# A change to a kernel

A Trainium2 kernel in Tile for eight cores. Each change is traced through the code before it is run; then its result is given, and at the end why.

## The inputs

From the reference program:

~~~python
kernel_name = 'mk_perceiver_d1_seqx_r2_55089e'
~~~

The reference program's inputs, by name, type and shape, before any split over the cores:

~~~text
x: bfloat16 [1, 512, 512]
ctx_1024: bfloat16 [1, 8192, 512]
L0_xattn_Wq: bfloat16 [512, 512]
L0_xattn_bq: bfloat16 [512]
L0_xattn_Wk: bfloat16 [512, 512]
L0_xattn_bk: bfloat16 [512]
L0_xattn_Wv: bfloat16 [512, 512]
L0_xattn_bv: bfloat16 [512]
L0_xattn_Wo: bfloat16 [512, 512]
L0_xattn_bo: bfloat16 [512]
L0_attn_W_qkv: bfloat16 [512, 1536]
L0_attn_qn_w: bfloat16 [512]
L0_attn_kn_w: bfloat16 [512]
L0_attn_W_out: bfloat16 [512, 512]
L0_attn_b_out: bfloat16 [512]
L0_ffn_Wr: bfloat16 [512, 8]
L0_ffn_router_bias: bfloat16 [8]
L0_ffn_Wg: bfloat16 [4, 512, 256]
L0_ffn_Wu: bfloat16 [4, 512, 256]
L0_ffn_Wd: bfloat16 [4, 256, 512]
L0_ffn_conv_w: bfloat16 [4, 1, 512]
L0_ffn_conv_b: bfloat16 [512]
~~~

## The kernel

This version passes the check below. Lines that stand in the diff are not repeated here, as marked.

~~~python
import math
import concourse.bass as bass
from concourse import mybir
from concourse.masks import make_identity
BF = mybir.dt.bfloat16
F32 = mybir.dt.float32
ALU = mybir.AluOpType
ACT = mybir.ActivationFunctionType
AX = mybir.AxisListType
ALL = ("core_a", "core_b", "hbm")
def input_shard_spec():
    return {
        "x": (None, ALL, None),
        "ctx_1024": (None, ALL, None),
        "L0_xattn_Wo": (ALL, None),
    }
def kernel(tc, ins, outs):
    nc = tc.nc
    V, S, G, T = nc.vector, nc.scalar, nc.gpsimd, nc.tensor
    out = outs[0][0]
    I = {k.replace("L0_", ""): (v[:] if len(v.shape) < 3 else v) for k, v in ins.items()}
    pid = nc.vector.partition_id()
    with (
        tc.sbuf_pool(name="w", bufs=1) as wp,
        tc.sbuf_pool(name="work", bufs=2) as kp,
        tc.psum_pool(name="ps", bufs=1) as pp,
    ):
        def big():
            return pp.tile([128, 2, 512], F32, name="big", tag="big", bufs=2)
        def med(shape, dt=F32):
            return pp.tile(shape, dt, name="med", tag="med", bufs=4)
        def W(shape, name, dt=BF):
            return wp.tile(shape, dt, name=name)
        def ld(eng, name, shape, src, dt=BF):
            t = W(shape, name, dt)
            eng.dma_start(out=t[:], in_=src)
            return t
        SP = nc.sync
        def after(dma, ins):
            tc.add_manual_dep(dma.ins, ins.ins.name,
                              mybir.DependencyInfo(mybir.DependencyClass.Sync, mybir.DependencyReason.DATA), reason="pace")
        xs = ld(SP, "xs", [64, 512], I["x"][0])
        wq = W([128, 4, 512], "wq")
        SP.dma_start(out=wq[:], in_=I["xattn_Wq"].rearrange("(p j) d -> p j d", j=4))
        bq = ld(S, "bq", [128, 4], I["xattn_bq"].rearrange("(p j) -> p j", j=4))
        wk = ld(SP, "wk", [128, 4, 512], I["xattn_Wk"].rearrange("(p j) d -> p j d", j=4))
        cx = W([128, 8, 512], "cx")
# ... lines 48 to 124 stand in the diff
        def transp64(src, name, strided, relu=False):
            ps = med([128, 4, 64], BF)
            sv = src[:].rearrange("t (p c) -> t c p", c=4) if strided else src[:].rearrange("t (c p) -> t c p", c=4)
            for c in range(4):
                T.transpose(ps[:, c, :], sv[:, c, :], ident[0:64, 0:64])
            r = W([128, 4, 64], name)
            if relu:
                V.tensor_scalar(out=r[:], in0=ps[:], scalar1=0.0, scalar2=None, op0=ALU.max)
# ... lines 133 to 139 stand in the diff
        ) as cc:
            sems = list(cc.sems)
            def bcast(dst, src, acq=None, **kw):
# ... lines 143 to 156 stand in the diff
                    T.matmul(ps[:, j, :], lhsT=wqT[:, c, j, :], rhs=xnT[:, c, :], start=c == 0, stop=c == 3)
            qpT = W([128, 4, 64], "qpT")
            V.tensor_tensor(out=qpT[:], in0=ps[:], in1=bq[:].unsqueeze(2).to_broadcast([128, 4, 64]), op=ALU.add)
            ps = med([128, 4, 64])
            for c in range(4):
                for j in range(4):
                    T.matmul(ps[:, c, :], lhsT=wk[:, j, c * 128:(c + 1) * 128], rhs=qpT[:, j, :], start=j == 0, stop=j == 3)
            qsT = W([128, 4, 64], "qsT")
            S.mul(qsT[:], ps[:], 1.0 / math.sqrt(32.0))
            bcast(qall[:], qsT[:], repeat="R p c a -> S p c R a")
            cxT = W([128, 4, 8, 128], "cxT")
            for j2 in range(4):
                ps = med([128, 2, 4, 128], BF)
                for jj in range(2):
# ... lines 171 to 178 stand in the diff
                wosv = wo[:].rearrange("t (p c) -> t c p", c=4)
                for j in range(4):
# ... lines 181 to 186 stand in the diff
                        T.matmul(ps[:, c, :], lhsT=wv[:, j, c * 128:(c + 1) * 128], rhs=woT[:, j, :], start=j == 0, stop=j == 3)
                for j in range(4):
# ... lines 189 to 219 stand in the diff
                V.tensor_reduce(out=nM[:], in_=mlr[t][:, :, 0], axis=AX.X, op=ALU.min)
                ew = kp.tile([128, 8], F32, name="ew")
# ... lines 222 to 360 stand in the diff
            bcast(halo[:, 1:9, :], hs[:].rearrange("p c a -> p (c a)"), repeat="R p f -> S p R f")
            hcv = W([128, 4, 67], "hcv")
            G.tensor_copy(hcv[:, :, 3:67], h2T[:])
# ... lines 364 to 436 stand in the diff
~~~

## The check

Each version is built for the chip and then run in the instruction-level simulator with its race detector on. The run must end, and the outputs must be finite and agree with the reference within bounds. A version can fail by a data race, a semaphore race, a deadlock, NaN or inf, wrong values, a read of memory that it has not written, or a refusal by the build. The simulator fills memory that was never written with NaN and refuses most reads of bytes that still belong to an earlier tile. Tile gives a tile its slot at its first write; tiles of one tag take their slots in the order in which the code first writes them, while other ready work may be reordered; a deadlock over slots is found when the kernel is built. The race detector takes semaphore waits and drains, with what follows from them, as order. Queue order serves between TensorE's matmuls and transposes, except in the row-tile case below; on another engine it does not order a compute instruction's write after an earlier compute instruction's read, whatever the distance. It also counts as data races, when nothing orders them, two engines on one PSUM bank and 32-partition quadrant, reads included; two matmuls from different row tiles of one tiling mode into one bank and quadrant; and two Pool instructions in which different Q7 cores both read or both write the same 16 partitions, the cores being counted from each operand's start partition. A wait on an engine's compute instruction covers its earlier compute instructions. Most reads of SBUF or PSUM bytes last written under another tensor's name are refused, padding included.

## Change 1, to the kernel above

~~~diff
--- before.py
+++ after.py
@@ -48,77 +48,86 @@
         csrc = I["ctx_1024"][0].rearrange("(p j) d -> p j d", j=8)
         SP.dma_start(out=cx[:, 0:4, :], in_=csrc[:, 0:4, :])
         SP.dma_start(out=cx[:, 4:8, :], in_=csrc[:, 4:8, :])
-        wo = ld(SP, "wo", [64, 512], I["xattn_Wo"])
-        bv = ld(SP, "bv", [128, 4], I["xattn_bv"].rearrange("(p j) -> p j", j=4))
-        bo = ld(SP, "bo", [64, 512], I["xattn_bo"].partition_broadcast(64))
+        wo = W([64, 512], "wo")
+        bv = W([128, 4], "bv")
+        rows = W([1, 3, 512], "rows")
         wv = W([128, 4, 512], "wv")
-        wv_dma = SP.dma_start(out=wv[:], in_=I["xattn_Wv"].rearrange("(p j) d -> p j d", j=4))
         wqkv = W([128, 4, 1536], "wqkv")
         qnw = W([64, 512], "qnw")
         knw = W([64, 512], "knw")
         wout = W([128, 4, 512], "wout")
-        bout = W([64, 512], "bout")
         wr = W([128, 4, 8], "wr")
         rb = W([64, 8], "rb")
         wg = W([128, 4, 4, 256], "wg")
         wu = W([128, 4, 4, 256], "wu")
         wd = W([128, 4, 2, 512], "wd")
         cw = W([128, 4, 4], "cw")
-        cb = W([64, 512], "cb")
         qkvs = I["attn_W_qkv"].rearrange("(p c) n -> p c n", c=4)
+        def l_wv(on):
+            after(SP.dma_start(out=wv[:], in_=I["xattn_Wv"].rearrange("(p j) d -> p j d", j=4)), on)
+            SP.dma_start(out=wo[:], in_=I["xattn_Wo"])
+            SP.dma_start(out=bv[:], in_=I["xattn_bv"].rearrange("(p j) -> p j", j=4))
+            SP.dma_start(out=cw[:], in_=I["ffn_conv_w"][:, 0, :].rearrange("k (p c) -> p k c", c=4))
         def l_qkv(i, on):
             after(SP.dma_start(out=wqkv[:, :, 512 * i:512 * i + 512], in_=qkvs[:, :, 512 * i:512 * i + 512]), on)
         def l_small(on):
-            after(SP.dma_start(out=knw[:], in_=I["attn_kn_w"].partition_broadcast(64)), on)
+            after(SP.dma_start(out=rows[:, 0, :], in_=I["xattn_bo"].partition_broadcast(1)), on)
+            SP.dma_start(out=knw[:], in_=I["attn_kn_w"].partition_broadcast(64))
             SP.dma_start(out=qnw[:], in_=I["attn_qn_w"].partition_broadcast(64))
-            SP.dma_start(out=bout[:], in_=I["attn_b_out"].partition_broadcast(64))
+        def l_small2(on):
+            after(SP.dma_start(out=rows[:, 1, :], in_=I["attn_b_out"].partition_broadcast(1)), on)
             SP.dma_start(out=wr[:], in_=I["ffn_Wr"].rearrange("(p c) n -> p c n", c=4))
             SP.dma_start(out=rb[:], in_=I["ffn_router_bias"].partition_broadcast(64))
-            SP.dma_start(out=cw[:], in_=I["ffn_conv_w"][:, 0, :].rearrange("k (p c) -> p k c", c=4))
-            SP.dma_start(out=cb[:], in_=I["ffn_conv_b"].partition_broadcast(64))
+            SP.dma_start(out=rows[:, 2, :], in_=I["ffn_conv_b"].partition_broadcast(1))
         def l_wout(on):
             after(SP.dma_start(out=wout[:], in_=I["attn_W_out"].rearrange("(p c) n -> p c n", c=4)), on)
         def l_gu(t, n, h, on):
             after(SP.dma_start(out=t[:, 2 * h:2 * h + 2], in_=I[n][2 * h:2 * h + 2].rearrange("e (p c) i -> p e c i", c=4)), on)
         def l_wd(h, on):
             after(SP.dma_start(out=wd[:, 2 * h:2 * h + 2], in_=I["ffn_Wd"][2 * h:2 * h + 2].rearrange("e (p a) n -> p e a n", a=2)), on)
+        zt = W([128, 512], "zt")
+        V.memset(zt[:], 0.0)
         ident = W([128, 128], "ident")
         make_identity(nc, ident[:])
-        nhalf = W([128, 1], "nhalf", F32)
-        V.memset(nhalf[:], -0.5)
-        sel = W([128, 16], "sel", F32)
-        V.tensor_reduce(out=sel[:], in_=ident[:].rearrange("p (r a) -> p a r", a=16), axis=AX.X, op=ALU.add)
-        selb = W([128, 16], "selb")
-        V.tensor_copy(selb[:], sel[:])
-        hmask = W([128, 4, 1], "hmask")
+        half = W([128, 2], "half", F32)
+        V.memset(half[:, 0:1], -0.5)
+        V.memset(half[:, 1:2], 0.5)
+        hmask = W([128, 1, 4], "hmask")
         V.memset(hmask[:], 0.0)
         for h in range(4):
-            V.memset(hmask[32 * h:32 * h + 32, h:h + 1, :], 1.0)
-        vaug = W([64, 16, 33], "vaug")
-        V.memset(vaug[:, :, 32:33], 1.0)
+            V.memset(hmask[32 * h:32 * h + 32, :, h:h + 1], 1.0)
+        ones = W([1, 64], "ones")
+        V.memset(ones[:], 1.0)
         halo = W([128, 9, 12], "halo")
         V.memset(halo[:], 0.0)
+        sc = W([64, 9], "sc", F32)
+        sb = W([64, 9], "sb", F32)
+        V.memset(sc[:, 8:9], 1e-9)
+        V.memset(sb[:, 8:9], 3.0e38)
         qall = W([128, 4, 8, 64], "qall")
         wvo = W([128, 8, 5, 64], "wvo")
         mlr = [W([128, 8, 2], f"mlr{t}", F32) for t in range(4)]
         orc = [W([128, 512], f"orc{t}") for t in range(4)]
         kvr = W([128, 8, 132], "kvr")
         yall = W([64, 8, 512], "yall")
-        def rstd_of(var, eps, scale=None):
-            t = kp.tile([64, 1], F32, name="rs_t")
-            if scale is None:
-                V.tensor_scalar(out=t[:], in0=var, scalar1=eps, scalar2=None, op0=ALU.add)
-            else:
-                V.tensor_scalar(out=t[:], in0=var, scalar1=scale, scalar2=eps, op0=ALU.mult, op1=ALU.add)
-            r = kp.tile([64, 1], F32, name="rs_r")
-            G.tensor_tensor(out=r[:], in0=t[:], in1=nhalf[0:64, :], op=ALU.pow)
+        def warm(dst, n):
+            for _ in range(n):
+                T.matmul(dst, lhsT=zt[:, 0:128], rhs=zt[:], start=True, stop=True, skip_group_check=True)
+        def power(t, up):
+            r = kp.tile([64, 1], F32, name="pw", bufs=6)
+            G.tensor_tensor(out=r[:], in0=t, in1=half[0:64, up:up + 1], op=ALU.pow)
             return r
-        def layernorm(src, name):
+        def stats(src):
             st = kp.tile([64, 6], F32, name="ln_st")
             V.bn_stats(out=st[:], in_=src)
             mv = kp.tile([64, 2], F32, name="ln_mv")
             V.bn_aggr(out=mv[:], in_=st[:])
-            r = rstd_of(mv[:, 1:2], 1e-5)
+            ve = kp.tile([64, 1], F32, name="ln_ve")
+            V.tensor_scalar(out=ve[:], in0=mv[:, 1:2], scalar1=1e-5, scalar2=None, op0=ALU.add)
+            return mv, ve
+        def layernorm(src, name):
+            mv, ve = stats(src)
+            r = power(ve[:], 0)
             h = W([64, 512], name)
             V.tensor_scalar(out=h[:], in0=src, scalar1=mv[:, 0:1], scalar2=r[:], op0=ALU.subtract, op1=ALU.mult)
             return h
@@ -133,7 +142,8 @@
             else:
                 V.tensor_copy(r[:], ps[:])
             return r
-        with tc.manual_schedule(engines={mybir.EngineType.PE, mybir.EngineType.Pool, mybir.EngineType.SP}), tc.collective(
+        ET = mybir.EngineType
+        with tc.manual_schedule(engines={ET.PE, ET.Pool, ET.SP, ET.DVE, ET.Activation}), tc.collective(
             replica_groups=[list(range(8))],
             shared_outs=[qall[:], wvo[:], kvr[:], halo[:, 1:9, :], yall[:]] + [m[:] for m in mlr] + [o[:] for o in orc],
             sems=13,
@@ -143,14 +153,20 @@
                 s = sems.pop()
                 inc = cc.remote_dma_broadcast_einops(dst, src, remote_sem=s, **kw)
                 cc.wait_inc(s, inc, acquire=[acq if acq is not None else dst])
+            wb = big()
+            warm(wb[:, 0, :], 9)
             xn = layernorm(xs[:], "xn")
-            xnT = transp64(xn, "xnT", False)
             wqT = W([128, 4, 4, 128], "wqT")
-            for j in range(4):
+            def wq_t(j):
                 ps = med([128, 4, 128], BF)
                 for c in range(4):
                     T.transpose(ps[:, c, :], wq[:, j, c * 128:(c + 1) * 128], ident[:])
                 (V.tensor_copy if j % 2 else S.copy)(wqT[:, :, j, :], ps[:])
+            xnT = transp64(xn, "xnT", False)
+            for j in range(4):
+                wq_t(j)
+            selb = W([128, 16], "selb")
+            sel = W([128, 16], "sel", F32)
             ps = med([128, 4, 64])
             for j in range(4):
                 for c in range(4):
@@ -171,8 +187,10 @@
                     for c in range(4):
                         T.transpose(ps[:, jj, c, :], cx[:, 2 * j2 + jj, c * 128:(c + 1) * 128], ident[:])
                 dst = cxT[:, :, 2 * j2:2 * j2 + 2, :].rearrange("p c j k -> p j c k")
-                (V.tensor_copy if j2 % 2 else S.copy)(dst, ps[:])
-            xb = W([64, 512], "xb", F32)
+                V.tensor_copy(dst[:, 0], ps[:, 0])
+                S.copy(dst[:, 1], ps[:, 1])
+            V.tensor_reduce(out=sel[:], in_=ident[:].rearrange("p (r a) -> p a r", a=16), axis=AX.X, op=ALU.add)
+            V.tensor_copy(selb[:], sel[:])
             dg = W([128, 4, 4, 128], "dg")
             def wvo_pre():
                 ps = med([128, 4, 64], BF)
@@ -181,6 +199,8 @@
                     T.transpose(ps[:, j, :], wosv[:, j, :], ident[0:64, 0:64])
                 woT = W([128, 4, 64], "woT")
                 S.copy(woT[:], ps[:])
+                return woT
+            def wvo_mm(woT):
                 ps = med([128, 5, 64])
                 for c in range(4):
                     for j in range(4):
@@ -189,31 +209,46 @@
                     T.matmul(ps[:, 4, :], lhsT=bv[:, j:j + 1].to_broadcast([128, 128]), rhs=woT[:, j, :], start=j == 0, stop=j == 3)
                 wvs = W([128, 5, 64], "wvs")
                 S.copy(wvs[:], ps[:])
-                return wvs
-            def xb_pre():
-                V.tensor_tensor(out=xb[:], in0=xs[:], in1=bo[:], op=ALU.add)
-                V.tensor_tensor(out=xb[:].rearrange("t (r a) -> t r a", r=8), in0=xb[:].rearrange("t (r a) -> t r a", r=8),
-                                in1=wvo[0:64, :, 4, :], op=ALU.add)
+                bcast(wvo[:], wvs[:], repeat="R p c a -> S p R c a")
             def dg_pre(k):
                 for c in range(4):
                     V.tensor_scalar(out=dg[:, k, c, :], in0=ident[:], scalar1=cw[:, k, c:c + 1], scalar2=None, op0=ALU.mult)
             oT = W([128, 4, 64], "oT")
-            sps, mls, pbs, pts, fs = {}, {}, {}, {}, {}
+            sps, mls, pbs, pts, tps = {}, {}, {}, {}, {}
             def score(t):
                 sp = sps[t] = big()
+                first = None
                 for hf in range(2):
                     for c in range(4):
                         i = T.matmul(sp[:, hf, :], lhsT=qall[:, c].rearrange("p r a -> p (r a)")[:, t::4],
                                      rhs=cxT[:, c, 4 * hf:4 * hf + 4, :], start=c == 0, stop=c == 3)
-                return i
-            def softmax(t):
-                sp = sps[t]
+                        first = first or i
+                return first
+            def rowmax(t):
                 ml = mls[t] = kp.tile([128, 2], F32, name="ml", bufs=4)
-                V.tensor_reduce(out=ml[:, 0:1], in_=sp[:].rearrange("p a b -> p (a b)"), axis=AX.X, op=ALU.max, negate=True)
+                V.tensor_reduce(out=ml[:, 0:1], in_=sps[t][:].rearrange("p a b -> p (a b)"), axis=AX.X, op=ALU.max, negate=True)
+            def expo(t):
+                ml = mls[t]
                 p = pbs[t] = kp.tile([128, 8, 128], BF, name="p")
-                S.activation(out=p[:].rearrange("p a b -> p (a b)"), in_=sp[:].rearrange("p a b -> p (a b)"), func=ACT.Exp,
+                S.activation(out=p[:].rearrange("p a b -> p (a b)"), in_=sps[t][:].rearrange("p a b -> p (a b)"), func=ACT.Exp,
                              bias=ml[:, 0:1], accum_out=ml[:, 1:2])
                 bcast(mlr[t][:], ml[:], repeat="R p f -> S p R f")
+            def ptrans(t):
+                tp = med([128, 8, 128], BF)
+                for j in range(8):
+                    T.transpose(tp[:, j, :], pbs[t][:, j, :], ident[:])
+                tps[t] = tp
+                pts[t] = kp.tile([128, 8, 128], BF, name="pT")
+            def pcopy(t):
+                V.tensor_copy(pts[t][:, 0:4, :], tps[t][:, 0:4, :])
+                S.copy(pts[t][:, 4:8, :], tps[t][:, 4:8, :])
+            def pv(t):
+                po = med([128, 512])
+                first = None
+                for j in range(8):
+                    i = T.matmul(po[:], lhsT=pts[t][:, j, :], rhs=cx[:, j, :], start=j == 0, stop=j == 7)
+                    first = first or i
+                return po, first
             def factor(t):
                 ml = mls[t]
                 nM = kp.tile([128, 1], F32, name="nM")
@@ -222,139 +257,178 @@
                 S.activation(out=ew[:], in_=mlr[t][:, :, 0], func=ACT.Exp, bias=nM[:], scale=-1.0)
                 eo = kp.tile([128, 1], F32, name="eo")
                 S.activation(out=eo[:], in_=ml[:, 0:1], func=ACT.Exp, bias=nM[:], scale=-1.0)
-                V.tensor_tensor(out=ew[:], in0=ew[:], in1=mlr[t][:, :, 1], op=ALU.mult)
+                el = kp.tile([128, 8], F32, name="el")
                 L = kp.tile([128, 1], F32, name="L")
-                V.tensor_reduce(out=L[:], in_=ew[:], axis=AX.X, op=ALU.add)
+                V.scalar_tensor_tensor(out=el[:], in0=ew[:], scalar=1.0, in1=mlr[t][:, :, 1], op0=ALU.mult, op1=ALU.mult, accum_out=L[:])
                 V.reciprocal(out=L[:], in_=L[:])
-                f = fs[t] = kp.tile([128, 1], F32, name="f")
+                f = kp.tile([128, 1], F32, name="f")
                 V.tensor_tensor(out=f[:], in0=eo[:], in1=L[:], op=ALU.mult)
-            def ptrans(t):
-                tp = med([128, 8, 128], BF)
-                for j in range(8):
-                    T.transpose(tp[:, j, :], pbs[t][:, j, :], ident[:])
-                pT = pts[t] = kp.tile([128, 8, 128], BF, name="pT")
-                V.tensor_copy(pT[:, 0:4, :], tp[:, 0:4, :])
-                S.copy(pT[:, 4:8, :], tp[:, 4:8, :])
-            def pv(t):
-                po = med([128, 512])
-                for j in range(8):
-                    i = T.matmul(po[:], lhsT=pts[t][:, j, :], rhs=cx[:, j, :], start=j == 0, stop=j == 7)
-                factor(t)
+                return f
+            def oscale(t, po, f):
                 os_ = kp.tile([128, 512], BF, name="os")
-                V.tensor_scalar(out=os_[:], in0=po[:], scalar1=fs[t][:], scalar2=None, op0=ALU.mult)
+                V.tensor_scalar(out=os_[:, 0:256], in0=po[:, 0:256], scalar1=f[:], scalar2=None, op0=ALU.mult)
+                S.mul(os_[:, 256:512], po[:, 256:512], f[:])
                 bcast(orc[t][:], os_[:], rearrange="R (S a) d -> S (R a) d")
-                return i
             def merge(t):
                 pm = med([128, 4, 16])
                 for c in range(4):
                     T.matmul(pm[:, c, :], lhsT=orc[t][:, c * 128:(c + 1) * 128], rhs=selb[:], start=True, stop=True)
                 S.copy(oT[:, :, t::4], pm[:])
             i = score(0)
+            l_wv(i)
+            rowmax(0)
+            expo(0)
+            i = score(1)
             l_small(i)
             l_qkv(1, i)
-            softmax(0)
-            wvs = wvo_pre()
-            i = score(1)
+            rowmax(1)
+            ptrans(0)
+            pcopy(0)
+            expo(1)
+            woT = wvo_pre()
+            i = score(2)
             l_qkv(2, i)
-            ptrans(0)
-            softmax(1)
-            bcast(wvo[:], wvs[:], repeat="R p c a -> S p R c a")
-            i = score(2)
+            rowmax(2)
+            wvo_mm(woT)
+            po, i = pv(0)
             l_qkv(0, i)
-            i = pv(0)
+            ptrans(1)
+            f = factor(0)
+            pcopy(1)
+            expo(2)
+            oscale(0, po, f)
+            i = score(3)
             l_wout(i)
-            ptrans(1)
-            softmax(2)
-            xb_pre()
-            i = score(3)
+            l_small2(i)
+            rowmax(3)
+            dg_pre(0)
+            po, i = pv(1)
             l_gu(wg, "ffn_Wg", 0, i)
-            i = pv(1)
+            ptrans(2)
+            f = factor(1)
+            pcopy(2)
+            expo(3)
+            oscale(1, po, f)
+            res = big()
+            R = res[0:64, 0, :]
+            Dm = res[:, 1, :]
+            merge(0)
+            ptrans(3)
+            pcopy(3)
+            po, i = pv(2)
             l_gu(wu, "ffn_Wu", 0, i)
-            ptrans(2)
-            softmax(3)
-            merge(0)
-            i = pv(2)
-            dg_pre(0)
+            l_gu(wg, "ffn_Wg", 1, i)
+            f = factor(2)
+            oscale(2, po, f)
             dg_pre(1)
-            ptrans(3)
             merge(1)
-            i = pv(3)
-            merge(2)
-            merge(3)
+            po, i = pv(3)
+            l_gu(wu, "ffn_Wu", 1, i)
+            f = factor(3)
+            oscale(3, po, f)
             dg_pre(2)
             dg_pre(3)
-            ps = med([64, 8, 64])
+            def acc(lhsT, rhs, start=False, dst=None):
+                return T.matmul(R if dst is None else dst, lhsT=lhsT, rhs=rhs, start=start, stop=True, skip_group_check=True)
+            acc(ident[0:64, 0:64], xs[:], True)
+            acc(ones[:], rows[:, 0, :])
+            acc(ones[:], wvo[0:1, :, 4, :])
+            merge(2)
+            warm(Dm, 6)
+            merge(3)
             for c in range(4):
-                T.matmul(ps[:], lhsT=oT[:, c, :], rhs=wvo[:, :, c, :], start=c == 0, stop=c == 3)
-            x1 = W([64, 512], "x1", F32)
-            x1i = V.tensor_tensor(out=x1[:], in0=ps[:].rearrange("t r a -> t (r a)"), in1=xb[:], op=ALU.add)
-            h1 = layernorm(x1[:], "h1")
-            l_gu(wg, "ffn_Wg", 1, x1i)
-            l_gu(wu, "ffn_Wu", 1, x1i)
-            l_wd(0, x1i)
-            l_wd(1, x1i)
-            x1b = W([64, 512], "x1b", F32)
-            G.tensor_tensor(out=x1b[:], in0=x1[:], in1=bout[:], op=ALU.add)
-            h1T = transp64(h1, "h1T", True)
+                i = acc(oT[:, c, :], wvo[:, :, c, :])
+            warm(Dm, 6)
+            l_wd(0, i)
+            l_wd(1, i)
+            mv, ve = stats(R)
+            r = power(ve[:], 0)
+            xc = W([64, 512], "xc")
+            V.tensor_scalar(out=xc[:], in0=R, scalar1=mv[:, 0:1], scalar2=None, op0=ALU.subtract)
+            h1T = transp64(xc, "h1T", True)
+            r2 = kp.tile([64, 1], F32, name="r2")
+            V.scalar_tensor_tensor(out=r2[:], in0=r[:], scalar=1.0 / 512, in1=r[:], op0=ALU.mult, op1=ALU.mult)
+            ir = kp.tile([64, 1], F32, name="ir")
+            V.tensor_tensor(out=ir[:], in0=ve[:], in1=r[:], op=ALU.mult)
             def proj(i):
                 ps = med([64, 512])
                 for c in range(4):
                     T.matmul(ps[:], lhsT=h1T[:, c, :], rhs=wqkv[:, c, 512 * i:512 * i + 512], start=c == 0, stop=c == 3)
                 return ps
-            def rms(ps):
+            def sumsq(ps):
                 junk = kp.tile([64, 512], BF, name="junk")
                 ss = kp.tile([64, 1], F32, name="ss")
                 S.activation(out=junk[:], in_=ps[:], func=ACT.Square, accum_out=ss[:])
-                return rstd_of(ss[:], 1e-6, 1.0 / 512)
+                return ss
+            def msq(ss):
+                t = kp.tile([64, 1], F32, name="msq")
+                V.tensor_scalar(out=t[:], in0=ss[:], scalar1=r2[:], scalar2=1e-6, op0=ALU.mult, op1=ALU.add)
+                return t
             kps = proj(1)
-            rk = rms(kps)
-            kw = kp.tile([64, 512], F32, name="kw")
+            ss = sumsq(kps)
+            kw = W([64, 512], "kw")
             V.tensor_tensor(out=kw[:], in0=kps[:], in1=knw[:], op=ALU.mult)
+            pk = power(msq(ss)[:], 0)
             k2 = W([64, 512], "k2")
-            V.tensor_scalar(out=k2[:], in0=kw[:], scalar1=rk[:], scalar2=0.0, op0=ALU.mult, op1=ALU.max)
+            V.tensor_scalar(out=k2[:], in0=kw[:], scalar1=0.0, scalar2=None, op0=ALU.max)
             vps = proj(2)
-            S.copy(vaug[:, :, 0:32], vps[:].rearrange("t (h e) -> t h e", e=32))
             qps = proj(0)
-            rq = rms(qps)
-            q2 = W([64, 512], "q2")
-            V.scalar_tensor_tensor(out=q2[:], in0=qps[:], scalar=rq[:], in1=qnw[:], op0=ALU.mult, op1=ALU.mult)
+            s2 = kp.tile([64, 1], F32, name="s2")
+            V.scalar_tensor_tensor(out=s2[:], in0=pk[:], scalar=r[:], in1=r[:], op0=ALU.mult, op1=ALU.mult)
+            vaug = W([64, 16, 33], "vaug")
+            V.tensor_scalar(out=vaug[:, :, 32:33], in0=r[:].unsqueeze(2).to_broadcast([64, 16, 1]), scalar1=pk[:], scalar2=None, op0=ALU.mult)
+            vv = vps[:].rearrange("t (h e) -> t h e", e=32)
+            S.mul(vaug[:, 0:9, 0:32], vv[:, 0:9], s2[:])
+            V.tensor_scalar(out=vaug[:, 9:16, 0:32], in0=vv[:, 9:16], scalar1=s2[:], scalar2=None, op0=ALU.mult)
+            ssq = sumsq(qps)
             kvp = med([128, 4, 33])
             for g in range(4):
                 for h in range(4):
                     T.matmul(kvp[32 * h:32 * h + 32, g, :], lhsT=k2[:, (4 * g + h) * 32:(4 * g + h) * 32 + 32],
                              rhs=vaug[:, 4 * g + h, :], start=True, stop=True, skip_group_check=True)
             kvs = W([128, 132], "kvs")
-            S.copy(kvs[:], kvp[:].rearrange("p a b -> p (a b)"))
+            V.tensor_copy(kvs[:], kvp[:].rearrange("p a b -> p (a b)"))
             bcast(kvr[:], kvs[:], repeat="R p f -> S p R f")
+            q2 = W([64, 512], "q2")
+            V.tensor_tensor(out=q2[:], in0=qps[:], in1=qnw[:], op=ALU.mult)
+            pq = power(msq(ssq)[:], 1)
             qT = transp64(q2, "qT", False, relu=True)
-            t4 = W([128, 4, 132], "t4")
-            V.tensor_tensor(out=t4[:], in0=kvr[:, 0:4, :], in1=kvr[:, 4:8, :], op=ALU.add)
-            t2 = W([128, 2, 132], "t2")
-            V.tensor_tensor(out=t2[:], in0=t4[:, 0:2, :], in1=t4[:, 2:4, :], op=ALU.add)
-            kvt = W([128, 4, 1, 33], "kvt")
-            V.tensor_tensor(out=kvt[:].rearrange("p a o b -> p (a o b)"), in0=t2[:, 0, :], in1=t2[:, 1, :], op=ALU.add)
-            kvb = W([128, 4, 4, 33], "kvb")
+            eq = kp.tile([64, 1], F32, name="eq")
+            V.scalar_tensor_tensor(out=eq[:], in0=pq[:], scalar=1e-6, in1=ir[:], op0=ALU.mult, op1=ALU.mult)
+            acc(ones[:], rows[:, 1, :])
+            warm(Dm, 5)
+            kvp = med([128, 4, 33])
+            for s in range(8):
+                T.matmul(kvp[:].rearrange("p a b -> p (a b)"), lhsT=ident[:], rhs=kvr[:, s, :], start=s == 0, stop=s == 7)
+            ksb = W([128, 4, 4], "ksb")
+            V.tensor_tensor(out=ksb[:], in0=kvp[:, :, 32:33].to_broadcast([128, 4, 4]), in1=hmask[:].to_broadcast([128, 4, 4]), op=ALU.mult)
+            kvt = W([128, 4, 32], "kvt")
+            S.copy(kvt[:], kvp[:, :, 0:32])
+            dps = med([64, 16])
             for g in range(4):
-                V.tensor_tensor(out=kvb[:, g], in0=kvt[:, g].to_broadcast([128, 4, 33]), in1=hmask[:].to_broadcast([128, 4, 33]), op=ALU.mult)
-            ops = big()
+                T.matmul(dps[:, 4 * g:4 * g + 4], lhsT=qT[:, g, :], rhs=ksb[:, g, :], start=True, stop=True)
+            nps = med([128, 4, 64])
             for g in range(4):
-                T.matmul(ops[0:64, g // 2, (g % 2) * 132:(g % 2) * 132 + 132], lhsT=qT[:, g, :],
-                         rhs=kvb[:, g], start=True, stop=True)
-            ov = ops[0:64, :, 0:264].rearrange("t b (h e) -> t b h e", e=33)
-            den = kp.tile([64, 2, 8, 1], F32, name="den")
-            V.tensor_scalar(out=den[:], in0=ov[:, :, :, 32:33], scalar1=1e-6, scalar2=None, op0=ALU.add)
-            V.reciprocal(out=den[:], in_=den[:])
-            oo = W([64, 512], "oo")
-            for b in range(2):
-                V.tensor_tensor(out=oo[:, b * 256:(b + 1) * 256].rearrange("t (h e) -> t h e", e=32), in0=ov[:, b, :, 0:32],
-                                in1=den[:, b].to_broadcast([64, 8, 32]), op=ALU.mult)
-            ooT = transp64(oo, "ooT", True)
-            ps = med([64, 512])
+                for h in range(4):
+                    T.matmul(nps[32 * h:32 * h + 32, g, :], lhsT=kvt[32 * h:32 * h + 32, g, :],
+                             rhs=qT[32 * h:32 * h + 32, g, :], start=True, stop=True, skip_group_check=True)
+            den = kp.tile([64, 16], F32, name="den")
+            V.tensor_scalar(out=den[:], in0=dps[:], scalar1=eq[:], scalar2=None, op0=ALU.add)
+            rden = kp.tile([64, 16], BF, name="rden")
+            with nc.allow_low_precision("normaliser multiplies a bf16 product"):
+                V.reciprocal(out=rden[:], in_=den[:])
+            nT = W([128, 4, 64], "nT", F32)
+            S.copy(nT[:], nps[:])
+            rps = med([128, 4, 64])
+            for g in range(4):
+                T.matmul(rps[:, g, :], lhsT=rden[:, 4 * g:4 * g + 4].unsqueeze(2).to_broadcast([64, 4, 32]),
+                         rhs=ident[0:64, 0:64], start=True, stop=True)
+            ooT = W([128, 4, 64], "ooT")
+            V.tensor_tensor(out=ooT[:], in0=nT[:], in1=rps[:], op=ALU.mult)
             for c in range(4):
-                T.matmul(ps[:], lhsT=ooT[:, c, :], rhs=wout[:, c, :], start=c == 0, stop=c == 3)
-            x2 = W([64, 512], "x2", F32)
-            V.tensor_tensor(out=x2[:], in0=ps[:], in1=x1b[:], op=ALU.add)
-            h2 = layernorm(x2[:], "h2")
+                acc(ooT[:, c, :], wout[:, c, :])
+            warm(Dm, 8)
+            h2 = layernorm(R, "h2")
             h2T = transp64(h2, "h2T", True)
             hs = W([128, 4, 3], "hs")
             G.tensor_copy(hs[:], h2T[:, :, 61:64])
@@ -364,73 +438,77 @@
             rp = med([64, 8])
             for c in range(4):
                 T.matmul(rp[:], lhsT=h2T[:, c, :], rhs=wr[:, c, :], start=c == 0, stop=c == 3)
-            sc = kp.tile([64, 8], F32, name="sc")
-            S.activation(out=sc[:], in_=rp[:], func=ACT.Exp, scale=-1.0)
-            V.tensor_scalar(out=sc[:], in0=sc[:], scalar1=1.0, scalar2=None, op0=ALU.add)
-            V.reciprocal(out=sc[:], in_=sc[:])
-            sb = kp.tile([64, 8], F32, name="sb")
-            V.tensor_tensor(out=sb[:], in0=sc[:], in1=rb[:], op=ALU.add)
+            def gate(w, eh):
+                ps = med([128, 2, 2, 64])
+                for e in range(2):
+                    for a in range(2):
+                        for c in range(4):
+                            T.matmul(ps[:, e, a, :], lhsT=w[:, 2 * eh + e, c, a::2], rhs=h2T[:, c, :],
+                                     start=c == 0, stop=c == 3)
+                return ps
+            def tanh(ps):
+                th = kp.tile([128, 256], F32, name="th")
+                S.activation(out=th[:], in_=ps[:].rearrange("p e a t -> p (e a t)"), func=ACT.Tanh, scale=0.5)
+                return th
+            def silu2(th, ps):
+                g = kp.tile([128, 256], BF, name="gs")
+                V.scalar_tensor_tensor(out=g[:], in0=th[:], scalar=1.0, in1=ps[:].rearrange("p e a t -> p (e a t)"), op0=ALU.add, op1=ALU.mult)
+                return g
+            S.activation(out=sc[:, 0:8], in_=rp[:], func=ACT.Exp, scale=-1.0)
+            V.tensor_scalar(out=sc[:, 0:8], in0=sc[:, 0:8], scalar1=1.0, scalar2=None, op0=ALU.add)
+            V.reciprocal(out=sc[:, 0:8], in_=sc[:, 0:8])
+            V.tensor_tensor(out=sb[:, 0:8], in0=sc[:, 0:8], in1=rb[:], op=ALU.add)
             mx = kp.tile([64, 8], F32, name="mx")
-            V.max(out=mx[:], in_=sb[:])
-            wm = kp.tile([64, 8], F32, name="wm")
-            V.scalar_tensor_tensor(out=wm[:], in0=sb[:], scalar=mx[:, 1:2], in1=sc[:], op0=ALU.is_ge, op1=ALU.mult)
+            V.max(out=mx[:], in_=sb[:, 0:8])
+            g0p = gate(wg, 0)
+            th0 = tanh(g0p)
+            u0p = gate(wu, 0)
+            wm = kp.tile([64, 9], F32, name="wm")
             sm = kp.tile([64, 1], F32, name="sm")
-            V.tensor_reduce(out=sm[:], in_=wm[:], axis=AX.X, op=ALU.add)
-            V.tensor_scalar(out=sm[:], in0=sm[:], scalar1=1e-9, scalar2=None, op0=ALU.add)
+            V.scalar_tensor_tensor(out=wm[:], in0=sb[:], scalar=mx[:, 1:2], in1=sc[:], op0=ALU.is_ge, op1=ALU.mult, accum_out=sm[:])
             V.reciprocal(out=sm[:], in_=sm[:])
+            cwh = W([64, 4], "cwh")
+            V.tensor_scalar(out=cwh[:], in0=wm[:, 0:4], scalar1=sm[:], scalar2=0.5, op0=ALU.mult, op1=ALU.mult)
+            gs0 = silu2(th0, g0p)
+            g1p = gate(wg, 1)
+            th1 = tanh(g1p)
+            cps = med([128, 4, 1, 64])
+            for e in range(4):
+                T.matmul(cps[:, e, 0, :], lhsT=cwh[:, e:e + 1].to_broadcast([64, 128]), rhs=ident[0:64, 0:64], start=True, stop=True)
+            cwb = W([128, 4, 1, 64], "cwb", F32)
+            S.copy(cwb[:], cps[:])
+            u1p = gate(wu, 1)
+            hid = W([128, 4, 2, 64], "hid")
+            def finish_hid(eh, gs, ups):
+                uc = kp.tile([128, 2, 2, 64], BF, name="uc")
+                V.tensor_tensor(out=uc[:], in0=ups[:], in1=cwb[:, 2 * eh:2 * eh + 2].to_broadcast([128, 2, 2, 64]), op=ALU.mult)
+                V.tensor_tensor(out=hid[:, 2 * eh:2 * eh + 2].rearrange("p e a t -> p (e a t)"), in0=gs[:],
+                                in1=uc[:].rearrange("p e a t -> p (e a t)"), op=ALU.mult)
+            finish_hid(0, gs0, u0p)
+            gs1 = silu2(th1, g1p)
+            finish_hid(1, gs1, u1p)
             cwt = W([64, 8], "cwt", F32)
-            V.tensor_scalar(out=cwt[:], in0=wm[:], scalar1=sm[:], scalar2=None, op0=ALU.mult)
-            cwh = W([64, 4], "cwh")
-            V.tensor_scalar(out=cwh[:], in0=cwt[:, 0:4], scalar1=0.5, scalar2=None, op0=ALU.mult)
-            hid = W([128, 4, 2, 64], "hid")
-            yp = med([64, 512])
-            for eh in range(2):
-                gu = []
-                for w in (wg, wu):
-                    ps = med([128, 2, 2, 64])
-                    for e in range(2):
-                        for a in range(2):
-                            for c in range(4):
-                                T.matmul(ps[:, e, a, :], lhsT=w[:, 2 * eh + e, c, a::2], rhs=h2T[:, c, :],
-                                         start=c == 0, stop=c == 3)
-                    gu.append(ps)
-                if eh == 0:
-                    cps = big()
-                    for e in range(4):
-                        T.matmul(cps[:, 0, e * 64:(e + 1) * 64], lhsT=cwh[:, e:e + 1].to_broadcast([64, 128]),
-                                 rhs=ident[0:64, 0:64], start=True, stop=True)
-                    cwb = W([128, 4, 64], "cwb")
-                    S.copy(cwb[:].rearrange("p e t -> p (e t)"), cps[:, 0, 0:256])
-                th = kp.tile([128, 256], F32, name="th")
-                gf = gu[0][:].rearrange("p e a t -> p (e a t)")
-                S.activation(out=th[:], in_=gf, func=ACT.Tanh, scale=0.5)
-                V.scalar_tensor_tensor(out=th[:], in0=th[:], scalar=1.0, in1=gf, op0=ALU.add, op1=ALU.mult)
-                tb = kp.tile([128, 256], BF, name="tb")
-                V.tensor_tensor(out=tb[:], in0=th[:], in1=gu[1][:].rearrange("p e a t -> p (e a t)"), op=ALU.mult)
-                tbv = tb[:].rearrange("p (e a t) -> p e a t", e=2, a=2)
-                for a in range(2):
-                    V.tensor_tensor(out=hid[:, 2 * eh:2 * eh + 2, a, :], in0=tbv[:, :, a, :],
-                                    in1=cwb[:, 2 * eh:2 * eh + 2, :], op=ALU.mult)
+            V.tensor_scalar(out=cwt[:], in0=wm[:, 0:8], scalar1=sm[:], scalar2=None, op0=ALU.mult)
             c46 = kp.tile([64, 1], F32, name="c46")
             V.tensor_tensor(out=c46[:], in0=cwt[:, 4:5], in1=cwt[:, 6:7], op=ALU.add)
-            x2c = W([64, 512], "x2c", F32)
-            G.tensor_tensor(out=x2c[:], in0=x2[:], in1=cb[:], op=ALU.add)
-            r1 = W([64, 512], "r1", F32)
-            V.scalar_tensor_tensor(out=r1[:], in0=h2[:], scalar=c46[:], in1=x2c[:], op0=ALU.mult, op1=ALU.add)
-            rr = W([64, 512], "rr")
-            V.tensor_scalar(out=rr[:], in0=h2[:], scalar1=0.0, scalar2=cwt[:, 7:8], op0=ALU.max, op1=ALU.mult)
-            V.tensor_tensor(out=r1[:], in0=r1[:], in1=rr[:], op=ALU.add)
+            dgi = W([64, 2, 64], "dgi")
+            V.tensor_scalar(out=dgi[:, 0], in0=ident[0:64, 0:64], scalar1=c46[:], scalar2=None, op0=ALU.mult)
+            V.tensor_scalar(out=dgi[:, 1], in0=ident[0:64, 0:64], scalar1=cwt[:, 7:8], scalar2=None, op0=ALU.mult)
+            hr = W([64, 512], "hr")
+            V.tensor_scalar(out=hr[:], in0=h2[:], scalar1=0.0, scalar2=None, op0=ALU.max)
             V.tensor_copy(hcv[:, :, 0:3], halo[:, bass.ds(pid, 1), :].rearrange("p o (c a) -> p (o c) a", a=3))
+            acc(ones[:], rows[:, 2, :])
             for e in range(4):
                 for a in range(2):
-                    T.matmul(yp[:], lhsT=hid[:, e, a, :], rhs=wd[:, e, a, :], start=e == 0 and a == 0, stop=e == 3 and a == 1,
-                             skip_group_check=True)
-            ypv = yp[:].rearrange("t (p c) -> t c p", c=4)
+                    acc(hid[:, e, a, :], wd[:, e, a, :])
+            acc(dgi[:, 0], h2[:])
+            acc(dgi[:, 1], hr[:])
+            Rv = R.rearrange("t (p c) -> t c p", c=4)
             for c in range(4):
                 for k in range(4):
-                    T.matmul(ypv[:, c, :], lhsT=hcv[:, c, k:k + 64], rhs=dg[:, k, c, :], start=False, stop=c == 3 and k == 3,
-                             skip_group_check=True)
+                    acc(hcv[:, c, k:k + 64], dg[:, k, c, :], dst=Rv[:, c, :])
             y = W([64, 512], "y")
-            V.tensor_tensor(out=y[:], in0=yp[:], in1=r1[:], op=ALU.add)
+            V.tensor_copy(y[:, 0:256], R[:, 0:256])
+            S.copy(y[:, 256:512], R[:, 256:512])
             bcast(yall[:], y[:], repeat="R t d -> S t R d")
         nc.sync.dma_start(out=out.rearrange("(r t) d -> t r d", r=8), in_=yall[:])
~~~

### Trace

1. Hunks in order.
 - Loads: `bo`, `bout`, `cb` become `rows` [1,3,512]; `wo`, `bv`, `wv`, `cw` move into `l_wv`, and `l_small2` is new. `zt`, `half`, `ones` are new, `sc` and `sb` become [64, 9] tiles made here, `hmask` is reshaped, and `power`/`stats` replace `rstd_of`.
 - Schedule: DVE and Activation join `manual_schedule`. `warm` writes `wb` (tag big).
 - Cross-attention: `sel` moves, cx copies split over two engines, `softmax` splits into `rowmax` and `expo`, `pcopy` leaves `ptrans`, and the `factor` call and `oscale` leave `pv`.
 - Residual: `res` (tag big) holds R in its first bank and Dm in its second; `acc` accumulates there.
 - Linear attention: scales are deferred, `kvp` is summed on PE, `dps`/`nps`/`rps` replace `ops`, and `ooT` is formed directly.
 - Feed-forward: `gate`, `tanh`, `silu2`, `finish_hid`, `dgi`, with output copied from R.

2. Do big slots deadlock? Each tile takes two banks and there are two slots: wb, sp0, sp1, sp2, sp3, res. sp1 takes wb's slot, which only PE writes. sp2 needs `expo(0)`, issued before `score(2)`. sp3 needs `expo(1)`, before `score(3)`. res is first written at `acc(ident..., xs[:], True)`, after `expo(2)` and `expo(3)`. No later big tile exists. Closed.

3. Do med slots deadlock with five ordered engines? Four one-bank slots exist. `ptrans(1)` needs tp0 freed by `pcopy(0)`, earlier on both queues. `merge(0)` takes the slot of tp1, freed by `pcopy(1)`, ahead of `oscale(0)` on both queues. `pv(3)` needs the `merge(0)` pm freed by `S.copy(oT...)`. The qT transpose needs kps freed by `sumsq` and `kw`. The summed kvp needs vps freed by the two vaug writes. `u1p` needs g0p freed by `silu2(th0, g0p)`, ahead of it on DVE and after `th0`. `cps` needs rp freed by the Exp. Each release precedes its taker in issue order and waits on nothing behind the taker. Big plus med is 8 banks. Closed.

4. Do the kp tags close? `pT` has two slots: `pcopy(2)` needs `pv(0)`, and `pcopy(3)` needs `pv(1)`, both issued earlier. `p` for `expo(3)` needs `ptrans(1)`. `pw` has bufs=6 and five uses: xn, r, pk, pq, h2. `os` at `oscale(2)` needs the send of os0. Closed.

5. Semaphores: `sems=13`. The broadcasts are qall 1, wvo 1, mlr 4, orc 4, kvr 1, halo 1, yall 1: 13. The wvo broadcast is now inside `wvo_mm`, called once. Every core runs the same order, and `bcast` puts its send ahead of its `wait_inc` and of every read of the buffer it acquires, so no wait is met by a later send of the same core.

6. First reads: are `wo`, `bv`, `cw`, `rows` written in time? `l_wv` issues wo, bv and cw after a `score(0)` matmul; `wvo_pre` and `dg_pre(0)` come later. `rows[:, 0]` and `rows[:, 1]` are loaded in `l_small` and `l_small2`, `rows[:, 2]` also in the latter, all before their `acc`. `sc[:, 8:9]` and `sb[:, 8:9]` are memset, and columns 0:8 are written before the nine-wide read. Closed.

7. PSUM: can R lose its sum? Only the first `acc` has start=True. `warm(Dm, ...)` restarts in res's other bank, and the Trainium skill's PSUM page confines the clearing to one 2 KiB bank. Reads of R by `stats` and `xc` between accumulations are ordinary tile hazards that receive semaphores. The halves of tp, po, vps and R read by two engines share a bank, and Tile serializes those pairs. In `nps`, row tile h writes only quadrant h, so no quadrant sees two row tiles. Each of those matmuls is a single start, so cleared bits cost no data. Closed.

8. Operand legality: `power` runs on Pool with SBUF operands only (ve, msq, half). `ksb` and `finish_hid` each have one PSUM input. `rden` sits under the low-precision allowance. Closed.

9. Algebra of deferred scales. `xc` omits r, so k, v and q come out divided by r. `r2` = r²/512 restores the mean square. s2 = pk·r² carries the v and k scales, and column 32 gets r·pk. ir = ve·r = 1/r, and eq = 1e-6·sqrt(msq)/r, matching the epsilon after dividing out q's scale. The `0.5` in `cwh` pairs with `silu2`. The ninth column adds 1e-9 to `sm`. Closed.

10. Feature order of `ooT`. Removed: `ooT = transp64(oo, "ooT", True)`, whose strided view "t (p c) -> t c p" with c=4 puts feature 4p+c at [p, c]. That matched `in_=I["attn_W_out"].rearrange("(p c) n -> p c n", c=4)`, which puts row 4p+c at `wout[p, c]`.
 What order does the new one have? `qT = transp64(q2, "qT", False, relu=True)` puts feature 128g+p at [p, g]. `kvp[32 * h:32 * h + 32, g, :]` uses `k2[:, (4 * g + h) * 32:...]` and `vaug[:, 4 * g + h, :]`, so group g holds heads 4g..4g+3. `nps[32 * h:32 * h + 32, g, :]` has kvt's value column e on partition 32h+e, so it is feature 32(4g+h)+e = 128g+p. `rps` repeats `rden[:, 4g+h]` over 32 partitions in the same order.
 Numbers: ooT[0,1] is feature 128, while wout[0,1] is row 1. ooT[1,0] is feature 1, while wout[1,0] is row 4. ooT[5,2] is feature 261, while wout[5,2] is row 22. Only [0,0] and [127,3] agree along the ends.

11. Could a permutation elsewhere compensate? `qkvs` is "(p c) n -> p c n": only its input rows are permuted, and they match the strided `h1T`. Its columns are sliced 512·i in natural order, and `vv` is "t (h e)", also natural. The `l_wout` rearrangement is an unchanged context line. `acc(ooT[:, c, :], wout[:, c, :])` pairs them directly. Nothing undoes the mismatch, so the attention output multiplies permuted rows of W_out. The sum stays finite and enters R, then the layernorm, routing and final output.

12. Weighing: slots, semaphores, first writes and bank use close. The mismatch in step 10 is certain on every schedule and every core, raises no error, and changes the attention residual. Its size against the bounds depends on weight scales not printed, which leaves some chance that it stays within them. The forecast is finite values outside the bounds.

Verdict before the run: it gives wrong values (chance of passing: 9 in 100).

### Result

The version was refused by the build.

~~~text
AssertionError: matmul: the stationary operand (lhsT) lowers to [[16, 64], [1, 4], [0, 32]], which must be a [K, M] pattern with exactly one free dimension (got 3 dims including the partition dim); slice or rearrange lhsT so its free dims merge (the compiler back end: "RHS AP can only have one free dimension")
~~~

## Trying a fix

The message describes the stationary operand of the `rps` matmul: `rden[:, 4 * g:4 * g + 4].unsqueeze(2).to_broadcast([64, 4, 32])` steps 16 over 64 partitions, then 1 over four heads, then 0 over 32 copies. The last two do not merge, because four steps of 1 with 32 repeats are no single stride. The change added this line; its other broadcast lhsT operands repeat one column and merge. A repair must store the repeats: a [64, 512] bf16 tile, filled on VectorE after the reciprocal, gives each group 128 contiguous columns in unchanged head order. Step 10 separately found that `ooT` now holds feature 128c+p while `wout` holds row 4p+c; loading `wout` as "(c p) n -> p c n" pairs them, without bringing back the transposes that the change removed.

~~~diff
--- before.py
+++ after.py
@@ -81,5 +81,5 @@
             SP.dma_start(out=rows[:, 2, :], in_=I["ffn_conv_b"].partition_broadcast(1))
         def l_wout(on):
-            after(SP.dma_start(out=wout[:], in_=I["attn_W_out"].rearrange("(p c) n -> p c n", c=4)), on)
+            after(SP.dma_start(out=wout[:], in_=I["attn_W_out"].rearrange("(c p) n -> p c n", c=4)), on)
         def l_gu(t, n, h, on):
             after(SP.dma_start(out=t[:, 2 * h:2 * h + 2], in_=I[n][2 * h:2 * h + 2].rearrange("e (p c) i -> p e c i", c=4)), on)
@@ -418,9 +418,11 @@
             with nc.allow_low_precision("normaliser multiplies a bf16 product"):
                 V.reciprocal(out=rden[:], in_=den[:])
+            rdx = W([64, 512], "rdx")
+            V.tensor_copy(rdx[:].rearrange("t (h e) -> t h e", e=32), rden[:].unsqueeze(2).to_broadcast([64, 16, 32]))
             nT = W([128, 4, 64], "nT", F32)
             S.copy(nT[:], nps[:])
             rps = med([128, 4, 64])
             for g in range(4):
-                T.matmul(rps[:, g, :], lhsT=rden[:, 4 * g:4 * g + 4].unsqueeze(2).to_broadcast([64, 4, 32]),
+                T.matmul(rps[:, g, :], lhsT=rdx[:, 128 * g:128 * g + 128],
                          rhs=ident[0:64, 0:64], start=True, stop=True)
             ooT = W([128, 4, 64], "ooT")
~~~

Each `rps` matmul now has one free dimension of 128 with step 1, and `wout` rows match `ooT`. The new tile takes 1 KiB per partition and one VectorE copy placed before its readers, so no slot or semaphore count changes. Code after the refused line has not been built yet, and no numbers have been compared; a hidden fault in the feed-forward part or a race is the remaining risk, smaller than the chance of passing. Chance of passing: 77 in 100.

The patched version passed the check.

The run confirms that the patched version builds and passes, so the refusal is cured without undoing the change; it was not run on a chip. It adds a VectorE copy between the reciprocal and the `rps` matmuls and one more tile. Storing the repeats is one repair, not the only one as the try says: one matmul per head, with one column of `rden` repeated 32 times and its own 32 output partitions, would also have one free dimension. Both repairs went in together, so neither the new load order of `wout` nor the stored repeats was tested alone. The printed code shows no further place to mend.

## Why change 1 failed

The rule comes from the build's message: a stationary operand is a [K, M] pattern with one free dimension. Two free dimensions, each with a count above 1, merge only if the outer step equals the inner step times the inner count. Before the change the per-head broadcast was no matmul operand: `den[:, b].to_broadcast([64, 8, 32])` went into a VectorE `tensor_tensor`.

The value fault has its own rule: both operands of a contraction must hold the same feature at each partition and index. The strided `transp64(oo, "ooT", True)` kept that before.

On a chip. The build refuses this version, so no program exists and nothing reaches a chip.

The trace in hindsight. Step 8 went wrong. It claimed "Operand legality" but checked the Pool operands, the PSUM inputs and the low-precision allowance, and no matmul operand. Step 10 read only the values that the `rden` operand yields. Writing out its step and count pairs there would have shown the refusal.

Steps 10 and 11 found a real mismatch by the index arithmetic, and the patched version repairs it. But a build refusal comes before any value is compared, so the forecast in step 12 of finite values outside the bounds, and the verdict of wrong values, could not be met.

Step 7 holds: `warm(Dm, ...)` restarts only in the second bank, and the `nps` row tiles write distinct output quadrants. The patched version keeps these lines.

To carry over. When a change feeds a broadcast or sliced view to a matmul as `lhsT`, write its step and count pairs and check that the free dimensions merge into one; do this before following the values.
